# Graph convolution with batch normalisation followed by top-two routed expert feed-forward

A Trainium2 kernel in raw Bass, and a series of changes to it. Each change is traced through the code, then its result is given.

The kernel runs one instruction stream per engine and orders them only by counted semaphores. The tensor engine multiplies fp16 high and low halves in three passes into PSUM banks, the scalar engine evacuates banks and makes most of the high halves, the vector engine makes the low halves and the statistics, and the pool engine cuts weights, takes inverse roots and scatters rows by indirect DMA. The work goes through adjacency preparation, 16 tiles of 512 tokens of graph convolution, routing in two halves, a shared feed-forward and 78 routed tiles of 256 rows. Buffers come in pairs indexed by `u`, and several semaphores start with `RING` = 2 credits, so that a wait for `t + 1` speaks of tile t - 2 and a wait for `t + 1 + RING` of tile t. At some waits `wait_alone` issues the wait and then an increment of a separate counter.

## The inputs

The reference program's inputs, by name, type and shape:

~~~text
x: float32 [8, 1024, 128]
adj: float32 [1024, 1024]
L0_gnn_W1: float32 [256, 128]
L0_gnn_b1: float32 [256]
L0_gnn_g1: float32 [256]
L0_gnn_be1: float32 [256]
L0_gnn_W2: float32 [128, 256]
L0_gnn_b2: float32 [128]
L0_gnn_g2: float32 [128]
L0_gnn_be2: float32 [128]
L0_ffn_Wr: float32 [128, 8]
L0_ffn_W1s: float32 [128, 512]
L0_ffn_b1s: float32 [512]
L0_ffn_W2s: float32 [512, 128]
L0_ffn_b2s: float32 [128]
L0_ffn_W1p: float32 [8, 128, 512]
L0_ffn_b1p: float32 [8, 512]
L0_ffn_W2p: float32 [8, 512, 128]
L0_ffn_b2p: float32 [8, 128]
~~~

## The kernel

This version passes the check below. Parts that the changes do not touch are left out, as marked.

~~~python
import concourse.bass as bass
from concourse import mybir
from contextlib import ExitStack
P = 128
D = 128
NODES = 1024
BATCH = 8
TOK = BATCH * NODES
CH = NODES // P
BLK = TOK // P
H = 256
HG = H // P
F = 512
FC = F // P
E = 8
T = 512
NT = TOK // T
BT = T // P
HALVES = 2
HB = BLK // HALVES
HT = NT // HALVES
TR = 256
RB = TR // P
TILES = (2 * TOK // HALVES + E * (TR - 1)) // TR
NR = HALVES * TILES
ROW = D + 2
SKIP = 1 << 20
WSCALE = 256.0
EPS = 1e-5
BIG = 3.0e38
VEC = dict(b1=(0, HG), g1=(2, HG), be1=(4, HG), b2=(6, 1), g2=(7, 1), be2=(8, 1), b1s=(9, FC), b1p=(13, E * FC))
NVEC = 13 + E * FC
def build(nc, x, adj, W1, b1, g1, be1, W2, b2, g2, be2, Wr, W1s, b1s, W2s, b2s, W1p, b1p, W2p, b2p, out):
    f32, f16, i32 = mybir.dt.float32, mybir.dt.float16, mybir.dt.int32
    ALU = mybir.AluOpType
    ACT = mybir.ActivationFunctionType
    AX = mybir.AxisListType
    ds = bass.ds
    def wait_alone(engine, semaphore, value, tick):
        engine.wait_ge(semaphore, value)
        engine.sem_inc(tick, 1)
    ctx = ExitStack()
    with ctx:
        def sb(name, cols, dt=f32, parts=P):
            return ctx.enter_context(nc.sbuf_tensor(name, [parts, cols], dt))
        def sem(name):
            return ctx.enter_context(nc.semaphore(name))
        xres = sb("xres", BLK * D)
        region1 = sb("region1", 16384)
        region2 = sb("region2", 16384)
# ... lines 51 to 91 left out
        GB = 8
# ... lines 93 to 131 left out
        bank = [ctx.enter_context(nc.psum_tensor(f"bank{n}", [P, 512], f32)) for n in range(8)]
        wsc = nc.dram_tensor("weights_cut", (E + 1, P, 2048), f16, kind="Internal").ap()
        xs = nc.dram_tensor("rows_by_expert", (NR * TR, ROW), f32, kind="Internal").ap()
        ys = nc.dram_tensor("rows_by_token", (2 * TOK, D), f32, kind="Internal").ap()
        small_loaded = sem("small_loaded")
        late_loaded, b2p_loaded = sem("late_loaded"), sem("b2p_loaded")
        adj_loaded = [sem(f"adj_loaded{c}") for c in range(CH)]
        x_loaded = [sem(f"x_loaded{b}") for b in range(BATCH)]
        pool_made = sem("pool_made")
        pool_pow = sem("pool_pow")
        act_tick, pool_tick = sem("act_tick"), sem("pool_tick")
        pow_in = sem("pow_in")
        dve = sem("dve")
        act_s = sem("act_s")
        w_raw = [sem(f"w_raw{u}") for u in range(2)]
        w_cut = sem("w_cut")
        w_chain = sem("w_chain")
        w_kept = [sem(f"w_kept{u}") for u in range(2)]
        wall_loaded = sem("wall_loaded")
        trash_stored = sem("trash_stored")
        prep_t = sem("prep_t")
        prep_hi = sem("prep_hi")
        prep_ready = sem("prep_ready")
        adj_eye = sem("adj_eye")
        at_t, at_hi_done, at_lo_done = sem("at_t"), sem("at_hi_done"), sem("at_lo_done")
        colsum_done = sem("colsum_done")
        rowsum_done = sem("rowsum_done")
        diagd_done = sem("diagd_done")
        dinv_in_psum = sem("dinv_in_psum")
        xn_f, xn_h, xn_l = sem("xn_f"), sem("xn_h"), sem("xn_l")
        agg_done, agg_f, agg_h, agg_l = sem("agg_done"), sem("agg_f"), sem("agg_h"), sem("agg_l")
        up1_done, up1_out = sem("up1_done"), sem("up1_out")
        bn_ready = sem("bn_ready")
        c_relu, c_hi, c_lo, c_mm, c_out, c_stat = (sem(n) for n in ("c_relu", "c_hi", "c_lo", "c_mm", "c_out", "c_stat"))
        y_done, y_t, x2_done = sem("y_done"), sem("y_t"), sem("x2_done")
        row_done, row_t, xt_f, xt_l, lg_done, lg_out = (
            sem(n) for n in ("row_done", "row_t", "xt_f", "xt_l", "lg_done", "lg_out"))
        exp_in, exp_done = sem("exp_in"), sem("exp_done")
        oh_ready, rank_done, route_ready = sem("oh_ready"), sem("rank_done"), sem("route_ready")
        dispatched = [sem(f"dispatched{s}") for s in range(HALVES)]
        stats_done, bias_in = sem("stats_done"), sem("bias_in")
        ids_read, hi_r, dest_made = sem("ids_read"), sem("hi_r"), sem("dest_made")
        up_done, gelu_done, lo_done, down_done, ffn_out = (
            sem(n) for n in ("up_done", "gelu_done", "lo_done", "down_done", "ffn_out"))
        xr_loaded = [sem(f"xr_loaded{u}") for u in range(2)]
        xr_t, xr_h, xr_l = sem("xr_t"), sem("xr_h"), sem("xr_l")
# ... lines 178 to 182 left out
        RING = 2
        block = ctx.enter_context(nc.Block())
        W1S, W1L, W2S, W2L = 0, 512, 1024, 1536
        NSH = NT * FC
        @block.sync
        def _(sp):
            def rows(v, n, at):
                sp.dma_start(vrows[at:at + n, :], v).then_inc(small_loaded, 16)
# ... lines 191 to 208 left out
            def raw(u, w1, w2):
                sp.dma_start(wraw[u][:, 0:F], w1).then_inc(w_raw[u], 16)
                sp.dma_start(wraw[u][:, F:2 * F].rearrange("p (c d) -> p c d", c=FC), w2).then_inc(w_raw[u], 16)
            def keep(u, e):
                sp.dma_start(wsc[ds(e, 1), :, :].rearrange("o p n -> (o p) n"), wcut[u]).then_inc(w_kept[u], 16)
# ... lines 214 to 216 left out
            with sp.Fori(0, E // 2) as i:
# ... lines 218 to 220 left out
                for u in range(2):
                    sp.wait_ge(w_cut, 2 * i + u + 2)
                    keep(u, 2 * i + u)
            sp.wait_ge(pool_made, 9)
            with sp.Fori(0, NR) as k:
                sp.dma_start(xs[ds(k * TR, TR), :].rearrange("(j p) n -> p j n", p=P),
# ... lines 227 to 231 left out
            def load_rows(u, g, use):
                sp.wait_ge(xr_t, use)
                sp.wait_ge(ids_read, use)
                sp.dma_start(xr[u].rearrange("p (j n) -> p j n", j=RB),
                             xs[ds(g * TR, TR), :].rearrange("(j p) n -> p j n", p=P)).then_inc(xr_loaded[u], 16)
            sp.wait_ge(x2_done, NT + RING)
            sp.dma_start(b2p_rep, b2p.rearrange("(o e) d -> o (e d)", o=1).broadcast_to((P, E * D))).then_inc(b2p_loaded, 16)
            sp.wait_ge(dispatched[0], 16 * 2 * HB)
# ... lines 240 to 254 left out
            def load_y(u, n):
                for k in range(2):
                    sp.dma_start(yload[u][k].rearrange("p (b d) -> p b d", b=GB),
                                 ys[ds(k * TOK + n * GB * P, GB * P), :].rearrange("(b p) d -> p b d", p=P)).then_inc(y_loaded[u], 16)
            def store(n):
                sp.dma_start(out[ds(n * GB * P, GB * P), :].rearrange("(b p) d -> p b d", p=P),
                             xres[:, ds(n * GB * D, GB * D)].rearrange("p (b d) -> p b d", b=GB)).then_inc(stored, 16)
# ... lines 262 to 274 left out
        def _(pool):
            pool.memset(ident[:, :], 0.0).then_inc(pool_made, 1)
            pool.memset(before16[:, :], 1.0).then_inc(pool_made, 1)
            pool.wait_ge(pool_made, 2)
            pool.affine_select(out=ident[:, :], in_=ident[:, :], compare_op=ALU.not_equal, fill=1.0,
                               base=0, pattern=[[-1, P]], channel_multiplier=1).then_inc(pool_made, 1)
            pool.affine_select(out=before16[:, :], in_=before16[:, :], compare_op=ALU.is_gt, fill=0.0,
                               base=0, pattern=[[1, P]], channel_multiplier=-1).then_inc(pool_made, 1)
            pool.memset(onesf[:, :], 1.0)
            pool.memset(ones16[:, :], 1.0)
            pool.memset(ones_hb[:, :], 1.0)
            pool.memset(mhalf[:, :], -0.5).then_inc(pool_made, 1)
            pool.iota(desc8[:, :], [[-1, E]], base=E, channel_multiplier=0, allow_small_or_imprecise_dtypes=True)
            pool.iota(asc8[:, :], [[1, E]], base=0, channel_multiplier=0, allow_small_or_imprecise_dtypes=True)
            pool.iota(tile_at[:, :], [[TR, TILES]], base=0, channel_multiplier=0,
                      allow_small_or_imprecise_dtypes=True).then_inc(pool_made, 1)
            pool.memset(trash[:, :], 0.0).then_inc(pool_made, 1)
            pool.wait_ge(pool_made, 7)
            tv = trash[:, :].rearrange("p (j n) -> p j n", j=RB)
            pool.iota(tv[:, :, D:D + 1].bitcast(i32), [[P, RB], [0, 1]], base=SKIP, channel_multiplier=1).then_inc(pool_made, 1)
            pool.memset(tv[:, :, D + 1:D + 2], -1.0).then_inc(pool_made, 1)
            def inverse_root(o, v, n, turn):
                pool.wait_ge(pow_in, turn)
                pool.tensor_tensor(o, v, mhalf[:, 0:n], ALU.pow).then_inc(pool_pow, 1)
            inverse_root(dinv[:, :], diag[:, :], CH, 1)
            for b in range(BATCH):
                inverse_root(rstd[:, b * CH:(b + 1) * CH], sm2[:, b * CH:(b + 1) * CH], CH, b + 2)
            pool.iota(ids[:, :], [[P, BLK]], base=0, channel_multiplier=1).then_inc(pool_made, 1)
            def cut(u, turn, kept):
                v = wraw[u].rearrange("p (w f) -> p w f", w=2)
                parts = wcut[u].rearrange("p (w s f) -> p w s f", w=2, s=2)
                wait_alone(pool, w_raw[u], 32 * turn, pool_tick)
                pool.tensor_scalar(v, v, WSCALE, None, ALU.mult).then_inc(w_chain, 1)
                if kept is not None:
                    pool.wait_ge(w_kept[u], kept)
                return v, parts
            def cut2(u, v, parts, c):
                wait_alone(pool, w_chain, c + 1, pool_tick)
                pool.tensor_copy(parts[:, :, 0, :], v).then_inc(w_chain, 1)
                pool.wait_ge(w_chain, c + 2)
                pool.tensor_tensor(parts[:, :, 1, :], v, parts[:, :, 0, :], ALU.subtract).then_inc(w_cut, 1)
            v, parts = cut(0, 1, None)
            cut2(0, v, parts, 0)
            v, parts = cut(0, 2, 16)
            cut2(0, v, parts, 2)
            v, parts = cut(1, 1, None)
            cut2(1, v, parts, 4)
            with pool.Fori(1, E // 2) as i:
                for u in range(2):
                    v, parts = cut(u, i + (2 if u == 0 else 1), 16 * i + (16 if u == 0 else 0))
                    cut2(u, v, parts, 4 * i + 2 * u + 2)
            inverse_root(bna[:, 0:HG], bnv[:, 0:HG], HG, BATCH + 2)
            with pool.Fori(0, NT // 2) as i:
                for u in range(2):
                    pool.wait_ge(c_relu, 2 * (2 * i + u) + 2)
                    wait_alone(pool, c_mm, 2 * i + u + 1, pool_tick)
                    pool.tensor_copy(hr_hi[u], hr[u]).then_inc(c_hi, 1)
            inverse_root(bna[:, HG:HG + 1], bnv[:, HG:HG + 1], 1, BATCH + 3)
            Q = BLK // 4
            for q in range(4):
                inverse_root(rstd[:, q * Q:(q + 1) * Q], sm2[:, q * Q:(q + 1) * Q], Q, BATCH + 4 + q)
            pool.wait_ge(trash_stored, 16 * NR)
            for s in range(HALVES):
                pool.wait_ge(route_ready, s + 1)
                for n in range(HB):
                    for k in range(2):
                        blk = s * HB + n
                        pool.indirect_dma_start(xs, bass.IndirectOffsetOnAxis(idx[k][:, blk:blk + 1], 0),
                                                pay[s][:, n * ROW:(n + 1) * ROW], None).then_inc(dispatched[s], 16)
            with pool.Fori(0, NR // 2) as i:
                for u in range(2):
                    wait_alone(pool, ffn_out, 2 * i + u + 1 + NT + RING, pool_tick)
                    for j in range(RB):
                        pool.indirect_dma_start(ys, bass.IndirectOffsetOnAxis(rdest[u][:, j:j + 1], 0),
                                                yr[u][:, j * D:(j + 1) * D], None,
                                                bounds_check=2 * TOK - 1, oob_is_err=False).then_inc(returned[u], 16)
        @block.scalar
        def _(act):
            act.sem_inc(c_out, RING)
            act.sem_inc(gelu_done, FC)
            act.wait_ge(prep_t, 1)
            nc.scalar.activation(vec[:, :], bank[7][:, 0:NVEC], ACT.Copy).then_inc(prep_hi, 1)
            nc.scalar.activation(w1t_hi[:, :], bank[6][:, 0:H], ACT.Copy, scale=WSCALE).then_inc(prep_hi, 1)
            nc.scalar.activation(w2t_hi[:, :], bank[6][:, H:2 * H], ACT.Copy, scale=WSCALE).then_inc(prep_hi, 1)
            atv = at_hi.rearrange("p (m n) -> p m n", m=CH)
            for c in range(CH):
                act.wait_ge(adj_eye, c + 1)
                if c:
                    act.wait_ge(rowsum_done, c)
                nc.scalar.activation(junk, adjn[:, c * NODES:(c + 1) * NODES], ACT.Copy,
                                     accum_out=rsum[:, c:c + 1]).then_inc(rowsum_done, 1)
                for h in range(2):
                    act.wait_ge(at_t, 2 * c + h + 1)
                    nc.scalar.activation(atv[:, 4 * h:4 * h + 4, c * P:(c + 1) * P],
                                         bank[2 * (c % 2) + h][:, :].rearrange("p (m n) -> p m n", m=4),
                                         ACT.Copy).then_inc(at_hi_done, 1)
            act.wait_ge(dinv_in_psum, 1)
            for h in range(2):
                nc.scalar.activation(dinvrow[:, h * T:(h + 1) * T], bank[5 + h][:, :], ACT.Copy).then_inc(act_s, 1)
            def xn_high(b):
                wait_alone(act, xn_f, b + 1, act_tick)
                nc.scalar.activation(xn_hi[:, ds(b * NODES, NODES)], xnf, ACT.Copy).then_inc(xn_h, 1)
            def agg_high(u, t):
                act.wait_ge(agg_f, t + 1)
                nc.scalar.activation(agg_hi[u], aggf[u], ACT.Copy).then_inc(agg_h, 1)
            def hidden_out(u, t):
                for g in range(HG):
                    wait_alone(act, up1_done, 2 * t + g + 1, act_tick)
                    nc.scalar.activation(hpre[:, ds(g * TOK + t * T, T)], bank[2 + 2 * u + g][:, :], ACT.Identity,
                                         bias=vec[:, g:g + 1], scale=1.0 / WSCALE).then_inc(up1_out, 1)
            xn_high(0)
            agg_high(0, 0)
            with act.Fori(0, BATCH - 1) as b:
                xn_high(b + 1)
                agg_high(1, 2 * b + 1)
                hidden_out(0, 2 * b)
                agg_high(0, 2 * b + 2)
                hidden_out(1, 2 * b + 1)
            agg_high(1, NT - 1)
            hidden_out(0, NT - 2)
            hidden_out(1, NT - 1)
            act.wait_ge(bn_ready, 1)
            def relu(u, t):
                wait_alone(act, c_lo, t + 1, act_tick)
                for g in range(HG):
                    nc.scalar.activation(hr[u][:, g * T:(g + 1) * T], hpre[:, ds(g * TOK + t * T, T)], ACT.Relu,
                                         bias=bnc[:, g:g + 1], scale=bna[:, g:g + 1]).then_inc(c_relu, 1)
            def second_out(u, t):
                wait_alone(act, c_mm, t + 1 + RING, act_tick)
                nc.scalar.activation(out2[:, ds(t * T, T)], bank[u][:, :], ACT.Identity,
                                     bias=vec[:, 6:7], scale=1.0 / WSCALE).then_inc(c_out, 1)
            relu(0, 0)
            with act.Fori(0, NT // 2 - 1) as i:
                relu(1, 2 * i + 1)
                second_out(0, 2 * i)
                relu(0, 2 * i + 2)
                second_out(1, 2 * i + 1)
            relu(1, NT - 1)
            second_out(0, NT - 2)
            second_out(1, NT - 1)
            act.wait_ge(bn_ready, 2)
            with act.Fori(0, NT // 4) as q:
                for k in range(4):
                    wait_alone(act, y_t, 4 * q + k + 1, act_tick)
                    nc.scalar.activation(ybuf[k % 2], out2[:, ds((4 * q + k) * T, T)], ACT.Identity,
                                         bias=bnc[:, HG:HG + 1], scale=bna[:, HG:HG + 1]).then_inc(y_done, 1)
            for s in range(HALVES):
                with act.Fori(0, HT // 2) as i:
                    for u in range(2):
                        t = s * HT + 2 * i + u
                        wait_alone(act, row_t, t + 1, act_tick)
                        nc.scalar.activation(xt_hi[:, ds(t * T, T)], bank[2 + u][:, :], ACT.Copy)
                        act.wait_ge(lg_done, t + 1)
                        nc.scalar.activation(xt32[u], bank[2 + u][:, :], ACT.Copy).then_inc(xt_f, 1)
                act.wait_ge(exp_in, s + 1)
                nc.scalar.activation(rt[3], rt[2], ACT.Exp).then_inc(exp_done, 1)
            def gelu_shared(u, t, c):
                act.wait_ge(up_done, FC * t + c + 1)
                act.wait_ge(lo_done, FC * t + c + 1)
                nc.scalar.activation(h32[:, c * T:(c + 1) * T], bank[c][:, :], ACT.Gelu,
                                     bias=vec[:, VEC["b1s"][0] + c:VEC["b1s"][0] + c + 1], scale=1.0 / WSCALE)
                nc.scalar.activation(h_hi[u][:, c * T:(c + 1) * T], bank[c][:, :], ACT.Gelu,
                                     bias=vec[:, VEC["b1s"][0] + c:VEC["b1s"][0] + c + 1],
                                     scale=1.0 / WSCALE).then_inc(gelu_done, 1)
# ... lines 439 to 441 left out
                    for c in range(FC):
                        gelu_shared(u, 2 * i + u, c)
            def row_high(u, g):
                act.wait_ge(xr_t, g + 1)
                nc.scalar.activation(xr_hi[u], bank[6 + u][:, 0:TR], ACT.Copy).then_inc(xr_h, 1)
            def gelu_routed(u, g):
                e = act.value_load(tile_e[0:1, ds(g, 1)], min_val=0, max_val=E - 1)
                for c in range(FC):
                    act.wait_ge(up_done, NSH + FC * g + c + 1)
                    wait_alone(act, lo_done, NSH + FC * g + c + 1, act_tick)
                    nc.scalar.activation(h32[:, c * TR:(c + 1) * TR], bank[c][:, 0:TR], ACT.Gelu,
                                         bias=vec[:, ds(e * FC + VEC["b1p"][0] + c, 1)],
                                         scale=1.0 / WSCALE).then_inc(gelu_done, 1)
            act.wait_ge(lo_done, NSH + FC)
            row_high(0, 0)
            row_high(1, 1)
            gelu_routed(0, 0)
            with act.Fori(0, NR // 2 - 1) as i:
                for u in range(2):
# ... lines 461 to 464 left out
        def _(v):
            count = [0]
            def link(ins, base=None):
                count[0] += 1
                ins.then_inc(dve, 1)
                v.wait_ge(dve, count[0] if base is None else base + count[0])
            tt, ts, stt = nc.vector.tensor_tensor, nc.vector.tensor_scalar, nc.vector.scalar_tensor_tensor
            v.sem_inc(lo_done, FC)
            for ring in (c_lo, x2_done, xt_l, lg_out, ffn_out, xr_l):
                v.sem_inc(ring, RING)
            v.wait_ge(prep_hi, 3)
            stt(w1t_lo[:, :], bank[6][:, 0:H], WSCALE, w1t_hi[:, :], ALU.mult, ALU.subtract)
            stt(w2t_lo[:, :], bank[6][:, H:2 * H], WSCALE, w2t_hi[:, :], ALU.mult, ALU.subtract).then_inc(prep_ready, 1)
            def at_low(c):
                lov = at_lo.rearrange("p (m n) -> p m n", m=CH)
                hiv = at_hi.rearrange("p (m n) -> p m n", m=CH)
                for h in range(2):
                    v.wait_ge(at_hi_done, 2 * c + h + 1)
                    tt(lov[:, 4 * h:4 * h + 4, c * P:(c + 1) * P],
                       bank[2 * (c % 2) + h][:, :].rearrange("p (m n) -> p m n", m=4),
                       hiv[:, 4 * h:4 * h + 4, c * P:(c + 1) * P], ALU.subtract).then_inc(at_lo_done, 1)
            v.wait_ge(pool_made, 3)
            for c in range(CH):
                dblk = adjn[:, c * NODES + c * P:c * NODES + (c + 1) * P]
                v.wait_ge(adj_loaded[c], 16)
                tt(dblk, dblk, ident[:, :], ALU.add).then_inc(adj_eye, 1)
                v.wait_ge(adj_eye, c + 1)
                link(stt(junkd, dblk, 1.0, ident[:, :], ALU.mult, ALU.mult, accum_out=diag[:, c:c + 1]))
                if c:
                    at_low(c - 1)
            at_low(CH - 1)
            v.wait_ge(rowsum_done, CH)
            v.wait_ge(colsum_done, 1)
            link(tt(rsum[:, :], rsum[:, :], bank[4][:, 0:CH], ALU.add))
            tt(diag[:, :], rsum[:, :], diag[:, :], ALU.subtract).then_inc(pow_in, 1)
            def variance(b0, n, base=None):
                sv = st[:, :].rearrange("p (b s) -> p b s", s=6)[:, b0:b0 + n, :]
                w = slice(b0, b0 + n)
                tt(msum[:, w], sv[:, :, 1], sv[:, :, 4], ALU.add)
                tt(sm2[:, w], sv[:, :, 2], sv[:, :, 5], ALU.add)
                link(tt(sdiff[:, w], sv[:, :, 1], sv[:, :, 4], ALU.subtract), base)
                ts(mean[:, w], msum[:, w], 0.5, None, ALU.mult)
                link(stt(sdiff[:, w], sdiff[:, w], D / 4.0, sdiff[:, w], ALU.mult, ALU.mult), base)
                link(tt(sm2[:, w], sm2[:, w], sdiff[:, w], ALU.add), base)
                ts(sm2[:, w], sm2[:, w], 1.0 / D, EPS, ALU.mult, ALU.add).then_inc(pow_in, 1)
# ... lines 510 to 522 left out
            def normalise(b):
                for j in range(CH):
                    n = b * CH + j
                    ins = ts(xnf[:, j * D:(j + 1) * D], xres[:, ds(n * D, D)], mean[:, ds(n, 1)], rstd[:, ds(n, 1)],
                             ALU.subtract, ALU.mult)
                ins.then_inc(xn_f, 1)
                v.wait_ge(xn_h, b + 1)
                tt(xn_lo[:, ds(b * NODES, NODES)], xnf, xn_hi[:, ds(b * NODES, NODES)], ALU.subtract).then_inc(xn_l, 1)
            def agg_low(u, t, wait_free):
                v.wait_ge(agg_done, t + 1)
                if wait_free:
                    v.wait_ge(up1_done, 2 * t - 2)
                tt(aggf[u], bank[u][:, :], dinvrow[:, u * T:(u + 1) * T], ALU.mult).then_inc(agg_f, 1)
                v.wait_ge(agg_h, t + 1)
                tt(agg_lo[u], aggf[u], agg_hi[u], ALU.subtract).then_inc(agg_l, 1)
            def hidden_stats(t):
                v.wait_ge(up1_out, 2 * t + 2)
                for g in range(HG):
                    ins = nc.vector.bn_stats(st_bn[:, ds((g * NT + t) * 6, 6)], hpre[:, ds(g * TOK + t * T, T)])
                return ins
# ... lines 543 to 566 left out
            def c_low(u, t):
                v.wait_ge(c_hi, t + 1)
                tt(hr_lo[u], hr[u], hr_hi[u], ALU.subtract).then_inc(c_lo, 1)
            def c_stats(t):
                v.wait_ge(c_out, t + 1 + RING)
                return nc.vector.bn_stats(st_bn[:, ds(t * 6, 6)], out2[:, ds(t * T, T)])
            c_low(0, 0)
# ... lines 574 to 587 left out
            for q in range(4):
                with v.Fori(0, 2) as i:
                    for u in range(2):
                        t = 4 * q + 2 * i + u
                        v.wait_ge(y_t, t + 1 + RING)
                        tile = xres[:, ds(t * T, T)]
                        tt(tile, tile, bank[u][:, :], ALU.add).then_inc(x2_done, 1)
                        v.wait_ge(x2_done, t + 1 + RING)
                        for j in range(BT):
                            ins = nc.vector.bn_stats(st[:, ds((t * BT + j) * 6, 6)], xres[:, ds(t * T + j * D, D)])
                        ins.then_inc(stats_done, 1)
                v.wait_ge(stats_done, 4 * (q + 1))
                variance(q * BLK // 4, BLK // 4)
            def rows_out(s, t, tl):
                for j in range(BT):
                    n = t * BT + j
                    ins = ts(pay[s][:, ds((tl * BT + j) * ROW, D)], xres[:, ds(n * D, D)], mean[:, ds(n, 1)], rstd[:, ds(n, 1)],
                             ALU.subtract, ALU.mult)
                ins.then_inc(row_done, 1)
            def rows_low(u, t, tl):
                v.wait_ge(xt_f, t + 1)
                tt(xt_lo[:, ds(t * T, T)], bank[2 + u][:, :], xt_hi[:, ds(t * T, T)], ALU.subtract).then_inc(xt_l, 1)
                v.wait_ge(lg_done, t + 1 + RING)
                return nc.vector.tensor_copy(rt[0][:, ds(tl * BT * E, BT * E)], bank[4 + u][:, 0:BT * E]).then_inc(lg_out, 1)
            def eb(ap):
                return ap.rearrange("p (b o) -> p b o", o=1).broadcast_to((P, HB, E))
            def be(ap):
                return ap.rearrange("p (o e) -> p o e", o=1).broadcast_to((P, HB, E))
            def three(ap):
                return ap.rearrange("p (b e) -> p b e", e=E)
            reduce = nc.vector.tensor_reduce
            for s in range(HALVES):
                v.wait_ge(pool_pow, BATCH + 3 + 2 * (s + 1))
                if s == 0:
                    v.wait_ge(pool_made, 10)
                    v.wait_ge(w_kept[0], 16 * (1 + E // 2))
                    v.wait_ge(w_kept[1], 16 * (E // 2))
# ... lines 625 to 631 left out
                rows_low(1, s * HT + HT - 1, HT - 1)
                v.wait_ge(lg_out, s * HT + HT + RING)
                L, Z, X, EX = rt[0], rt[1], rt[2], rt[3]
                oh1, oh2 = rt[4], rt[5]
# ... lines 636 to 700 left out
            def shared_low(u, t, c):
                v.wait_ge(gelu_done, FC * (t + 1) + c + 1)
                tt(h_lo[u][:, c * T:(c + 1) * T], h32[:, c * T:(c + 1) * T], h_hi[u][:, c * T:(c + 1) * T],
                   ALU.subtract).then_inc(lo_done, 1)
            def shared_out(u, t):
                tile = xres[:, ds(t * T, T)]
                tv = tile.rearrange("p (j d) -> p j d", j=BT)
                tt(tv, tv, b2s_rep[:, :].rearrange("p (o d) -> p o d", o=1).broadcast_to((P, BT, D)), ALU.add).then_inc(bias_in, 1)
                v.wait_ge(bias_in, t + 1)
                v.wait_ge(down_done, t + 1 + RING)
                stt(tile, bank[4 + u][:, :], 1.0 / WSCALE, tile, ALU.mult, ALU.add).then_inc(ffn_out, 1)
            v.wait_ge(late_loaded, 32)
            for c in range(FC):
# ... lines 714 to 722 left out
            shared_out(1, NT - 1)
            def row_low(u, g, turn):
                v.wait_ge(xr_loaded[u], 16 * turn)
                xv = xr[u].rearrange("p (j n) -> p j n", j=RB)
                ts(rflag[u], xv[:, :, D + 1], tile_f[:, ds(g, 1)], float(TOK), ALU.is_equal, ALU.mult).then_inc(dest_made, 1)
                v.wait_ge(xr_h, g + 1)
                tt(xr_lo[u], bank[6 + u][:, 0:TR], xr_hi[u], ALU.subtract).then_inc(xr_l, 1)
                v.wait_ge(dest_made, g + 1)
                tt(dest_all[:, ds(g * RB, RB)], rflag[u], xv[:, :, D].bitcast(i32), ALU.add).then_inc(ids_read, 1)
            def routed_cut(u, g):
                for c in range(0, FC, 2):
                    w = slice(c * TR, (c + 2) * TR)
                    v.wait_ge(gelu_done, NSH + FC * (g + 1) + c + 2)
                    v.wait_ge(down_done, NT + g + 1)
                    nc.vector.tensor_copy(h_hi[u][:, w], h32[:, w]).then_inc(hi_r, 1)
                    v.wait_ge(hi_r, 2 * g + c // 2 + 1)
                    tt(h_lo[u][:, w], h32[:, w], h_hi[u][:, w], ALU.subtract).then_inc(lo_done, 2)
            def routed_out(u, g, free):
                e = v.value_load(tile_e[0:1, ds(g, 1)], min_val=0, max_val=E - 1)
                if free is not None:
                    v.wait_ge(returned[u], free)
                nc.vector.tensor_copy(rdest[u], dest_all[:, ds(g * RB, RB)])
                v.wait_ge(down_done, NT + g + 1 + RING)
                yv = yr[u].rearrange("p (j d) -> p j d", j=RB)
                stt(yv, bank[4 + u][:, 0:TR].rearrange("p (j d) -> p j d", j=RB), 1.0 / WSCALE,
                    b2p_rep[:, ds(e * D, D)].rearrange("p (o d) -> p o d", o=1).broadcast_to((P, RB, D)),
                    ALU.mult, ALU.add).then_inc(ffn_out, 1)
            v.wait_ge(route_ready, HALVES)
            v.wait_ge(b2p_loaded, 16)
# ... lines 752 to 766 left out
            routed_out(1, NR - 1, 16 * RB * (NR // 2 - 1))
            def combine(u, n, turn):
                v.wait_ge(y_loaded[u], 32 * turn)
                for k, done in enumerate((y_used, combined)):
                    for j in range(GB):
                        blk = n * GB + j
                        acc = xres[:, ds(blk * D, D)]
                        ins = stt(acc, yload[u][k][:, j * D:(j + 1) * D], wgt[k][:, ds(blk, 1)], acc, ALU.mult, ALU.add)
                    ins.then_inc(done, 1)
                    if k == 0:
                        v.wait_ge(y_used, n + 1)
# ... lines 778 to 781 left out
        def _(pe):
# ... lines 783 to 785 left out
            def three_pass(o, l, r, start, stop, last_inc=None):
                (lh, ll), (rh, rl) = l, r
                mm(o, lh, rh, start=start, stop=False)
                mm(o, lh, rl, start=False, stop=False)
                return mm(o, ll, rh, start=False, stop=stop)
            pe.wait_ge(small_loaded, 16 * 10)
            pe.wait_ge(pool_made, 5)
            transpose(bank[7][:, 0:NVEC], vrows[0:NVEC, :], ident[0:NVEC, 0:NVEC])
            for g in range(HG):
# ... lines 795 to 816 left out
            def aggregate(u, b, t, free):
                pe.wait_ge(xn_l, b + 1)
                if free is not None:
                    pe.wait_ge(agg_f, free)
                for m in range(CH):
                    l = (xn_hi[:, ds((b * CH + m) * D, D)], xn_lo[:, ds((b * CH + m) * D, D)])
                    w = slice(m * NODES + u * T, m * NODES + (u + 1) * T)
                    ins = three_pass(bank[u][:, :], l, (at_hi[:, w], at_lo[:, w]), m == 0, m == CH - 1)
                ins.then_inc(agg_done, 1)
            def first_product(u, t, free):
                pe.wait_ge(agg_l, t + 1)
                if free is not None:
                    pe.wait_ge(up1_out, free)
                for g in range(HG):
                    w = slice(g * P, (g + 1) * P)
                    three_pass(bank[2 + 2 * u + g][:, :], (w1t_hi[:, w], w1t_lo[:, w]), (agg_hi[u], agg_lo[u]),
                               True, True).then_inc(up1_done, 1)
            pe.wait_ge(at_lo_done, 2 * CH)
            pe.wait_ge(act_s, 2)
# ... lines 836 to 848 left out
            with pe.Fori(0, NT // 2) as i:
                for u in range(2):
                    t = 2 * i + u
                    pe.wait_ge(c_lo, t + 1 + RING)
                    pe.wait_ge(c_out, t + 1)
                    for g in range(HG):
                        w = slice(g * P, (g + 1) * P)
                        r = (hr_hi[u][:, g * T:(g + 1) * T], hr_lo[u][:, g * T:(g + 1) * T])
                        ins = three_pass(bank[u][:, :], (w2t_hi[:, w], w2t_lo[:, w]), r, g == 0, g == HG - 1)
                    ins.then_inc(c_mm, 1)
            with pe.Fori(0, NT // 2) as i:
                for u in range(2):
# ... lines 861 to 863 left out
                    for j in range(BT):
                        ins = transpose(bank[u][:, j * P:(j + 1) * P], ybuf[u][:, j * P:(j + 1) * P], ident[:, :])
                    ins.then_inc(y_t, 1)
            pe.wait_ge(late_loaded, 32)
            def rows_t(s, u, t, tl):
                pe.wait_ge(row_done, t + 1)
                pe.wait_ge(xt_l, t + 1)
                for j in range(BT):
                    ins = transpose(bank[2 + u][:, j * P:(j + 1) * P], pay[s][:, (tl * BT + j) * ROW:(tl * BT + j) * ROW + D], ident[:, :])
                ins.then_inc(row_t, 1)
            def logits(u, t):
                pe.wait_ge(xt_f, t + 1)
                pe.wait_ge(lg_out, t + 1)
                for j in range(BT):
                    ins = mm(bank[4 + u][:, j * E:(j + 1) * E], xt32[u][:, j * P:(j + 1) * P], wr_sb[:, :], start=True, stop=True)
                ins.then_inc(lg_done, 1)
            for s in range(HALVES):
                rows_t(s, 0, s * HT, 0)
# ... lines 882 to 890 left out
            SW = E * 2048
            def shared_up(t):
                for c in range(FC):
                    pe.wait_ge(gelu_done, FC * t + c + 1)
                    a, b_ = SW + W1S + c * P, SW + W1L + c * P
                    three_pass(bank[c][:, :], (wall[:, a:a + P], wall[:, b_:b_ + P]),
                               (xt_hi[:, ds(t * T, T)], xt_lo[:, ds(t * T, T)]), True, True).then_inc(up_done, 1)
            def shared_down(u, t):
                pe.wait_ge(lo_done, FC * (t + 2))
                pe.wait_ge(ffn_out, t + 1)
                for j in range(BT):
                    for c in range(FC):
                        l = tuple(h[:, c * T + j * P:c * T + (j + 1) * P] for h in (h_hi[u], h_lo[u]))
                        a, b_ = SW + W2S + c * D, SW + W2L + c * D
                        ins = three_pass(bank[4 + u][:, j * D:(j + 1) * D], l, (wall[:, a:a + D], wall[:, b_:b_ + D]),
                                         c == 0, c == FC - 1)
                ins.then_inc(down_done, 1)
            pe.wait_ge(x2_done, NT + RING)
            pe.wait_ge(xt_l, NT + RING)
            pe.wait_ge(lg_out, NT + RING)
            shared_up(0)
            with pe.Fori(0, NT // 2 - 1) as i:
# ... lines 913 to 917 left out
            shared_down(1, NT - 1)
            def routed_t(u, g, turn):
                pe.wait_ge(xr_loaded[u], 16 * turn)
                pe.wait_ge(xr_l, g + 1)
                for j in range(RB):
                    ins = transpose(bank[6 + u][:, j * P:(j + 1) * P], xr[u][:, j * ROW:j * ROW + D], ident[:, :])
                ins.then_inc(xr_t, 1)
            def routed_up(u, g):
                e = pe.value_load(tile_e[0:1, ds(g, 1)], min_val=0, max_val=E - 1)
                pe.wait_ge(xr_l, g + 1 + RING)
                for c in range(FC):
                    pe.wait_ge(gelu_done, NSH + FC * g + c + 1)
                    l = (wall[:, ds(e * 2048 + W1S + c * P, P)], wall[:, ds(e * 2048 + W1L + c * P, P)])
                    three_pass(bank[c][:, 0:TR], l, (xr_hi[u], xr_lo[u]), True, True).then_inc(up_done, 1)
            def routed_down(u, g):
                e = pe.value_load(tile_e[0:1, ds(g, 1)], min_val=0, max_val=E - 1)
                pe.wait_ge(lo_done, NSH + FC * (g + 2))
                pe.wait_ge(ffn_out, NT + g + 1)
                for j in range(RB):
                    for c in range(FC):
                        l = tuple(h[:, c * TR + j * P:c * TR + (j + 1) * P] for h in (h_hi[u], h_lo[u]))
                        r = (wall[:, ds(e * 2048 + W2S + c * D, D)], wall[:, ds(e * 2048 + W2L + c * D, D)])
                        ins = three_pass(bank[4 + u][:, j * D:(j + 1) * D], l, r, c == 0, c == FC - 1)
                ins.then_inc(down_done, 1)
# ... lines 942 to 953 left out
INS = ["x", "adj"] + [f"L0_gnn_{n}" for n in ("W1", "b1", "g1", "be1", "W2", "b2", "g2", "be2")] + \
      [f"L0_ffn_{n}" for n in ("Wr", "W1s", "b1s", "W2s", "b2s", "W1p", "b1p", "W2p", "b2p")]
def kernel(**inputs):
# ... lines 957 to 962 left out
    for name in INS:
        a = np.ascontiguousarray(inputs[name])
        arrays[f"in_{name}"] = a
        args.append(nc.dram_tensor(f"in_{name}", a.shape, _mybir.dt.from_np(a.dtype), kind="ExternalInput").ap())
    out = nc.dram_tensor("result", (TOK, D), _mybir.dt.float32, kind="ExternalOutput").ap()
# ... lines 968 to 971 left out
~~~

## The check

Each version is built for the chip and then run in the instruction-level simulator with its race detector on. The run must end, and the outputs must be finite and agree with the reference within bounds. A version can fail by a data race (a PSUM bank conflict among them), a semaphore race, a deadlock, NaN or inf, wrong values, a read of memory that it has not written, or a refusal by the build. The simulator fills memory that was never written with NaN and refuses most reads of bytes that still belong to an earlier tile.

## Change 1, to the kernel above

~~~diff
--- before.py
+++ after.py
@@ -415,7 +415,7 @@
             act.wait_ge(bn_ready, 2)
             with act.Fori(0, NT // 4) as q:
                 for k in range(4):
-                    wait_alone(act, y_t, 4 * q + k + 1, act_tick)
+                    wait_alone(act, y_t, 4 * q + k + 1, prep_hi)
                     nc.scalar.activation(ybuf[k % 2], out2[:, ds((4 * q + k) * T, T)], ACT.Identity,
                                          bias=bnc[:, HG:HG + 1], scale=bna[:, HG:HG + 1]).then_inc(y_done, 1)
             for s in range(HALVES):
~~~

The wait on `y_t` before the activation into `ybuf` now increments `prep_hi` after it where it used to increment `act_tick`. Two things are to be checked: whether every wait on `prep_hi` can be met only after the three activations into `vec`, `w1t_hi` and `w2t_hi` have finished, and whether the activation into `ybuf[k % 2]` starts only after `y_t` reaches `4 * q + k + 1`.

The activations into `vec`, `w1t_hi` and `w2t_hi` each carry `.then_inc(prep_hi, 1)`, so their completions bring the count to 3. The vector engine passes `v.wait_ge(prep_hi, 3)` before its first `.then_inc(adj_eye, 1)`, and the scalar engine passes `act.wait_ge(adj_eye, c + 1)` eight times before it reaches the `ybuf` loop. The 4 x 4 = 16 new increments therefore start from a 3 that the three completions made, and raise it to 19. A wait for 3 or less is met by those completions and not by the new increments.

`wait_alone` issues `engine.wait_ge(semaphore, value)` first, then the increment, and the activation follows on the same stream. The target of the increment does not enter the wait. With t = 4q + k, the vector engine counts tile t as finished at `t + 1 + RING`, so `t + 1` means that the transposes of tile t - 2, the last readers of `ybuf[k % 2]`, have ended. The activation is held by exactly that value.

Verdict: it passes the check.

Result: the version passed the check.

## Change 2, to the kernel above

~~~diff
--- before.py
+++ after.py
@@ -327,7 +327,7 @@
             with pool.Fori(0, NT // 2) as i:
                 for u in range(2):
                     pool.wait_ge(c_relu, 2 * (2 * i + u) + 2)
-                    wait_alone(pool, c_mm, 2 * i + u + 1, pool_tick)
+                    wait_alone(pool, c_mm, 2 * i + u + 1, pool_made)
                     pool.tensor_copy(hr_hi[u], hr[u]).then_inc(c_hi, 1)
             inverse_root(bna[:, HG:HG + 1], bnv[:, HG:HG + 1], 1, BATCH + 3)
             Q = BLK // 4
~~~

In the loop that fills `hr_hi`, the increment after the wait on `c_mm` now goes to `pool_made` instead of `pool_tick`. Two things are to be checked: whether the vector engine's wait for `pool_made` at 10 implies that the `iota` into `ids` has finished, and whether each `tensor_copy` into `hr_hi[u]` is still held by both `c_relu` and `c_mm`.

The pool stream adds ten to `pool_made` before this loop: two memsets, two `affine_select`, `mhalf`, `tile_at`, `trash`, two fills of `tv`, and the `iota` into `ids` as the tenth. Behind that `iota`, `cut(0, 1, None)` issues a `tensor_scalar` counted in `w_chain`, and `cut2(0, v, parts, 0)` waits for `w_chain` at 1. The Trainium skill (GPSIMD Engine Reference) has each core start an instruction after its share of the one before, and an instruction complete when all eight cores are done. So `w_chain` at 1 puts the `iota` behind it. The 16 new increments come later and lift the count from 10 to 26; the value 10 still includes `ids`.

In the loop `pool.wait_ge(c_relu, 2 * (2 * i + u) + 2)` comes first, and needs two activations for each of the tiles 0 to t, t = 2i + u. Then `wait_alone` issues the wait for `c_mm` at t + 1, which with `RING` credits frees `hr_hi[u]` from tile t - 2. The increment and the `tensor_copy` stand behind both waits.

Verdict: it passes the check.

Result: the version passed the check.

## Change 3, to the kernel above

~~~diff
--- before.py
+++ after.py
@@ -422,7 +422,7 @@
                 with act.Fori(0, HT // 2) as i:
                     for u in range(2):
                         t = s * HT + 2 * i + u
-                        wait_alone(act, row_t, t + 1, act_tick)
+                        wait_alone(act, row_t, t + 1, prep_hi)
                         nc.scalar.activation(xt_hi[:, ds(t * T, T)], bank[2 + u][:, :], ACT.Copy)
                         act.wait_ge(lg_done, t + 1)
                         nc.scalar.activation(xt32[u], bank[2 + u][:, :], ACT.Copy).then_inc(xt_f, 1)
@@ -448,7 +448,7 @@
                 e = act.value_load(tile_e[0:1, ds(g, 1)], min_val=0, max_val=E - 1)
                 for c in range(FC):
                     act.wait_ge(up_done, NSH + FC * g + c + 1)
-                    wait_alone(act, lo_done, NSH + FC * g + c + 1, act_tick)
+                    wait_alone(act, lo_done, NSH + FC * g + c + 1, prep_hi)
                     nc.scalar.activation(h32[:, c * TR:(c + 1) * TR], bank[c][:, 0:TR], ACT.Gelu,
                                          bias=vec[:, ds(e * FC + VEC["b1p"][0] + c, 1)],
                                          scale=1.0 / WSCALE).then_inc(gelu_done, 1)
~~~

The increments after the `row_t` wait before `xt_hi` and after the `lo_done` wait in `gelu_routed` now go to `prep_hi` instead of `act_tick`. Two things are to be checked: whether the wait for `prep_hi` at 3 is met only by the three preparation activations, and whether the activation into `h32` in `gelu_routed` is held by both `up_done` and `lo_done`.

`prep_hi` gets its first three counts from the completions of the activations into `vec`, `w1t_hi` and `w2t_hi`. The vector engine raises `adj_eye` only behind `v.wait_ge(prep_hi, 3)`, and the scalar engine waits for `adj_eye` in each of its eight adjacency trips, long before the `row_t` loop. The new increments, 16 for `row_t` and 78 x 4 = 312 in `gelu_routed`, thus fall on a count already at 3. The wait for 3 is met by the three activations alone.

In `gelu_routed` the stream holds `act.wait_ge(up_done, NSH + FC * g + c + 1)`, then the wait for `lo_done`, then the increment, then the activation. With `NSH` = 64, `up_done` says that chunk c of tile g is in `bank[c]`. `lo_done` starts with 4 credits and gains 4 per tile, so 64 + 4g + c + 1 says that chunk c of tile g - 1 has been read from `h32`; for g = 0 the earlier wait for `NSH + FC` covers all 64 shared chunks. Both waits precede the write.

Verdict: it passes the check.

Result: the version passed the check.

## Change 4, to the kernel above

This one passes the check and is taken as given; a later change starts from it.

~~~diff
--- before.py
+++ after.py
@@ -379,7 +379,7 @@
                 nc.scalar.activation(agg_hi[u], aggf[u], ACT.Copy).then_inc(agg_h, 1)
             def hidden_out(u, t):
                 for g in range(HG):
-                    wait_alone(act, up1_done, 2 * t + g + 1, act_tick)
+                    act.wait_ge(up1_done, 2 * t + g + 1)
                     nc.scalar.activation(hpre[:, ds(g * TOK + t * T, T)], bank[2 + 2 * u + g][:, :], ACT.Identity,
                                          bias=vec[:, g:g + 1], scale=1.0 / WSCALE).then_inc(up1_out, 1)
             xn_high(0)
~~~

## Change 5, on top of change 3

~~~diff
--- before.py
+++ after.py
@@ -36,9 +36,9 @@
     ACT = mybir.ActivationFunctionType
     AX = mybir.AxisListType
     ds = bass.ds
-    def wait_alone(engine, semaphore, value, tick):
+    def wait_alone(engine, semaphore, value, own):
         engine.wait_ge(semaphore, value)
-        engine.sem_inc(tick, 1)
+        engine.wait_ge(own, 1)
     ctx = ExitStack()
     with ctx:
         def sb(name, cols, dt=f32, parts=P):
@@ -139,7 +139,6 @@
         x_loaded = [sem(f"x_loaded{b}") for b in range(BATCH)]
         pool_made = sem("pool_made")
         pool_pow = sem("pool_pow")
-        act_tick, pool_tick = sem("act_tick"), sem("pool_tick")
         pow_in = sem("pow_in")
         dve = sem("dve")
         act_s = sem("act_s")
@@ -303,13 +302,13 @@
             def cut(u, turn, kept):
                 v = wraw[u].rearrange("p (w f) -> p w f", w=2)
                 parts = wcut[u].rearrange("p (w s f) -> p w s f", w=2, s=2)
-                wait_alone(pool, w_raw[u], 32 * turn, pool_tick)
+                wait_alone(pool, w_raw[u], 32 * turn, pool_made)
                 pool.tensor_scalar(v, v, WSCALE, None, ALU.mult).then_inc(w_chain, 1)
                 if kept is not None:
                     pool.wait_ge(w_kept[u], kept)
                 return v, parts
             def cut2(u, v, parts, c):
-                wait_alone(pool, w_chain, c + 1, pool_tick)
+                wait_alone(pool, w_chain, c + 1, pool_made)
                 pool.tensor_copy(parts[:, :, 0, :], v).then_inc(w_chain, 1)
                 pool.wait_ge(w_chain, c + 2)
                 pool.tensor_tensor(parts[:, :, 1, :], v, parts[:, :, 0, :], ALU.subtract).then_inc(w_cut, 1)
@@ -327,7 +326,7 @@
             with pool.Fori(0, NT // 2) as i:
                 for u in range(2):
                     pool.wait_ge(c_relu, 2 * (2 * i + u) + 2)
-                    wait_alone(pool, c_mm, 2 * i + u + 1, pool_tick)
+                    wait_alone(pool, c_mm, 2 * i + u + 1, pool_made)
                     pool.tensor_copy(hr_hi[u], hr[u]).then_inc(c_hi, 1)
             inverse_root(bna[:, HG:HG + 1], bnv[:, HG:HG + 1], 1, BATCH + 3)
             Q = BLK // 4
@@ -343,7 +342,7 @@
                                                 pay[s][:, n * ROW:(n + 1) * ROW], None).then_inc(dispatched[s], 16)
             with pool.Fori(0, NR // 2) as i:
                 for u in range(2):
-                    wait_alone(pool, ffn_out, 2 * i + u + 1 + NT + RING, pool_tick)
+                    pool.wait_ge(ffn_out, 2 * i + u + 1 + NT + RING)
                     for j in range(RB):
                         pool.indirect_dma_start(ys, bass.IndirectOffsetOnAxis(rdest[u][:, j:j + 1], 0),
                                                 yr[u][:, j * D:(j + 1) * D], None,
@@ -372,14 +371,14 @@
             for h in range(2):
                 nc.scalar.activation(dinvrow[:, h * T:(h + 1) * T], bank[5 + h][:, :], ACT.Copy).then_inc(act_s, 1)
             def xn_high(b):
-                wait_alone(act, xn_f, b + 1, act_tick)
+                wait_alone(act, xn_f, b + 1, prep_hi)
                 nc.scalar.activation(xn_hi[:, ds(b * NODES, NODES)], xnf, ACT.Copy).then_inc(xn_h, 1)
             def agg_high(u, t):
                 act.wait_ge(agg_f, t + 1)
                 nc.scalar.activation(agg_hi[u], aggf[u], ACT.Copy).then_inc(agg_h, 1)
             def hidden_out(u, t):
                 for g in range(HG):
-                    wait_alone(act, up1_done, 2 * t + g + 1, act_tick)
+                    wait_alone(act, up1_done, 2 * t + g + 1, prep_hi)
                     nc.scalar.activation(hpre[:, ds(g * TOK + t * T, T)], bank[2 + 2 * u + g][:, :], ACT.Identity,
                                          bias=vec[:, g:g + 1], scale=1.0 / WSCALE).then_inc(up1_out, 1)
             xn_high(0)
@@ -395,12 +394,12 @@
             hidden_out(1, NT - 1)
             act.wait_ge(bn_ready, 1)
             def relu(u, t):
-                wait_alone(act, c_lo, t + 1, act_tick)
+                wait_alone(act, c_lo, t + 1, prep_hi)
                 for g in range(HG):
                     nc.scalar.activation(hr[u][:, g * T:(g + 1) * T], hpre[:, ds(g * TOK + t * T, T)], ACT.Relu,
                                          bias=bnc[:, g:g + 1], scale=bna[:, g:g + 1]).then_inc(c_relu, 1)
             def second_out(u, t):
-                wait_alone(act, c_mm, t + 1 + RING, act_tick)
+                wait_alone(act, c_mm, t + 1 + RING, prep_hi)
                 nc.scalar.activation(out2[:, ds(t * T, T)], bank[u][:, :], ACT.Identity,
                                      bias=vec[:, 6:7], scale=1.0 / WSCALE).then_inc(c_out, 1)
             relu(0, 0)
@@ -415,7 +414,7 @@
             act.wait_ge(bn_ready, 2)
             with act.Fori(0, NT // 4) as q:
                 for k in range(4):
-                    wait_alone(act, y_t, 4 * q + k + 1, act_tick)
+                    wait_alone(act, y_t, 4 * q + k + 1, prep_hi)
                     nc.scalar.activation(ybuf[k % 2], out2[:, ds((4 * q + k) * T, T)], ACT.Identity,
                                          bias=bnc[:, HG:HG + 1], scale=bna[:, HG:HG + 1]).then_inc(y_done, 1)
             for s in range(HALVES):
~~~

`wait_alone` now follows its wait with a second wait for an own semaphore at 1, `prep_hi` or `pool_made`; `act_tick` and `pool_tick` are deleted, and the pool's `ffn_out` wait becomes plain. Two things are to be checked: whether `prep_hi` and `pool_made` reach 1 without needing anything behind those waits, and whether the plain `ffn_out` wait holds every `indirect_dma_start` reading `rdest[u]` and `yr[u]`.

The first scalar call of `wait_alone` is in `xn_high(0)`. Ahead of it the scalar stream issues the three activations that raise `prep_hi` and passes `act.wait_ge(adj_eye, c + 1)`, while the vector engine raises `adj_eye` only behind `v.wait_ge(prep_hi, 3)`. So `prep_hi` stands at 3 when the first wait for 1 is met. On the pool, `pool.wait_ge(pool_made, 7)` precedes the first `cut`, so `pool_made` is at least 7 there. Counts only rise, so the second wait passes at once everywhere, and the first still carries its own value.

`ffn_out` begins with `RING` = 2, gains one per shared tile, 16 in all, and one per `routed_out`. For g = 2i + u the plain wait asks for g + 1 + `NT` + `RING`, the count made by the `stt` that writes `yr[u]` for tile g. The copy into `rdest[u]` stands before that `stt` on the vector queue, a strict FIFO, and the change does not touch that order. The wait precedes both `indirect_dma_start` calls on the pool stream, so both issue behind it.

Verdict: it passes the check.

Result: the version passed the check.

## Change 6, on top of change 4

This one passes the check and is taken as given; later changes start from it.

~~~diff
--- before.py
+++ after.py
@@ -139,7 +139,6 @@
         x_loaded = [sem(f"x_loaded{b}") for b in range(BATCH)]
         pool_made = sem("pool_made")
         pool_pow = sem("pool_pow")
-        act_tick, pool_tick = sem("act_tick"), sem("pool_tick")
         pow_in = sem("pow_in")
         dve = sem("dve")
         act_s = sem("act_s")
@@ -303,13 +302,13 @@
             def cut(u, turn, kept):
                 v = wraw[u].rearrange("p (w f) -> p w f", w=2)
                 parts = wcut[u].rearrange("p (w s f) -> p w s f", w=2, s=2)
-                wait_alone(pool, w_raw[u], 32 * turn, pool_tick)
+                pool.wait_ge(w_raw[u], 32 * turn)
                 pool.tensor_scalar(v, v, WSCALE, None, ALU.mult).then_inc(w_chain, 1)
                 if kept is not None:
                     pool.wait_ge(w_kept[u], kept)
                 return v, parts
             def cut2(u, v, parts, c):
-                wait_alone(pool, w_chain, c + 1, pool_tick)
+                pool.wait_ge(w_chain, c + 1)
                 pool.tensor_copy(parts[:, :, 0, :], v).then_inc(w_chain, 1)
                 pool.wait_ge(w_chain, c + 2)
                 pool.tensor_tensor(parts[:, :, 1, :], v, parts[:, :, 0, :], ALU.subtract).then_inc(w_cut, 1)
@@ -327,7 +326,7 @@
             with pool.Fori(0, NT // 2) as i:
                 for u in range(2):
                     pool.wait_ge(c_relu, 2 * (2 * i + u) + 2)
-                    wait_alone(pool, c_mm, 2 * i + u + 1, pool_tick)
+                    pool.wait_ge(c_mm, 2 * i + u + 1)
                     pool.tensor_copy(hr_hi[u], hr[u]).then_inc(c_hi, 1)
             inverse_root(bna[:, HG:HG + 1], bnv[:, HG:HG + 1], 1, BATCH + 3)
             Q = BLK // 4
@@ -343,7 +342,7 @@
                                                 pay[s][:, n * ROW:(n + 1) * ROW], None).then_inc(dispatched[s], 16)
             with pool.Fori(0, NR // 2) as i:
                 for u in range(2):
-                    wait_alone(pool, ffn_out, 2 * i + u + 1 + NT + RING, pool_tick)
+                    pool.wait_ge(ffn_out, 2 * i + u + 1 + NT + RING)
                     for j in range(RB):
                         pool.indirect_dma_start(ys, bass.IndirectOffsetOnAxis(rdest[u][:, j:j + 1], 0),
                                                 yr[u][:, j * D:(j + 1) * D], None,
@@ -372,7 +371,7 @@
             for h in range(2):
                 nc.scalar.activation(dinvrow[:, h * T:(h + 1) * T], bank[5 + h][:, :], ACT.Copy).then_inc(act_s, 1)
             def xn_high(b):
-                wait_alone(act, xn_f, b + 1, act_tick)
+                act.wait_ge(xn_f, b + 1)
                 nc.scalar.activation(xn_hi[:, ds(b * NODES, NODES)], xnf, ACT.Copy).then_inc(xn_h, 1)
             def agg_high(u, t):
                 act.wait_ge(agg_f, t + 1)
@@ -395,12 +394,12 @@
             hidden_out(1, NT - 1)
             act.wait_ge(bn_ready, 1)
             def relu(u, t):
-                wait_alone(act, c_lo, t + 1, act_tick)
+                act.wait_ge(c_lo, t + 1)
                 for g in range(HG):
                     nc.scalar.activation(hr[u][:, g * T:(g + 1) * T], hpre[:, ds(g * TOK + t * T, T)], ACT.Relu,
                                          bias=bnc[:, g:g + 1], scale=bna[:, g:g + 1]).then_inc(c_relu, 1)
             def second_out(u, t):
-                wait_alone(act, c_mm, t + 1 + RING, act_tick)
+                act.wait_ge(c_mm, t + 1 + RING)
                 nc.scalar.activation(out2[:, ds(t * T, T)], bank[u][:, :], ACT.Identity,
                                      bias=vec[:, 6:7], scale=1.0 / WSCALE).then_inc(c_out, 1)
             relu(0, 0)
@@ -415,14 +414,14 @@
             act.wait_ge(bn_ready, 2)
             with act.Fori(0, NT // 4) as q:
                 for k in range(4):
-                    wait_alone(act, y_t, 4 * q + k + 1, act_tick)
+                    act.wait_ge(y_t, 4 * q + k + 1)
                     nc.scalar.activation(ybuf[k % 2], out2[:, ds((4 * q + k) * T, T)], ACT.Identity,
                                          bias=bnc[:, HG:HG + 1], scale=bna[:, HG:HG + 1]).then_inc(y_done, 1)
             for s in range(HALVES):
                 with act.Fori(0, HT // 2) as i:
                     for u in range(2):
                         t = s * HT + 2 * i + u
-                        wait_alone(act, row_t, t + 1, act_tick)
+                        act.wait_ge(row_t, t + 1)
                         nc.scalar.activation(xt_hi[:, ds(t * T, T)], bank[2 + u][:, :], ACT.Copy)
                         act.wait_ge(lg_done, t + 1)
                         nc.scalar.activation(xt32[u], bank[2 + u][:, :], ACT.Copy).then_inc(xt_f, 1)
@@ -448,7 +447,7 @@
                 e = act.value_load(tile_e[0:1, ds(g, 1)], min_val=0, max_val=E - 1)
                 for c in range(FC):
                     act.wait_ge(up_done, NSH + FC * g + c + 1)
-                    wait_alone(act, lo_done, NSH + FC * g + c + 1, act_tick)
+                    act.wait_ge(lo_done, NSH + FC * g + c + 1)
                     nc.scalar.activation(h32[:, c * TR:(c + 1) * TR], bank[c][:, 0:TR], ACT.Gelu,
                                          bias=vec[:, ds(e * FC + VEC["b1p"][0] + c, 1)],
                                          scale=1.0 / WSCALE).then_inc(gelu_done, 1)
~~~

## Change 7, on top of change 6

~~~diff
--- before.py
+++ after.py
@@ -36,9 +36,6 @@
     ACT = mybir.ActivationFunctionType
     AX = mybir.AxisListType
     ds = bass.ds
-    def wait_alone(engine, semaphore, value, tick):
-        engine.wait_ge(semaphore, value)
-        engine.sem_inc(tick, 1)
     ctx = ExitStack()
     with ctx:
         def sb(name, cols, dt=f32, parts=P):
@@ -488,7 +485,7 @@
                 v.wait_ge(adj_loaded[c], 16)
                 tt(dblk, dblk, ident[:, :], ALU.add).then_inc(adj_eye, 1)
                 v.wait_ge(adj_eye, c + 1)
-                link(stt(junkd, dblk, 1.0, ident[:, :], ALU.mult, ALU.mult, accum_out=diag[:, c:c + 1]))
+                stt(junkd, dblk, 1.0, ident[:, :], ALU.mult, ALU.mult, accum_out=diag[:, c:c + 1])
                 if c:
                     at_low(c - 1)
             at_low(CH - 1)
~~~

The unused `wait_alone` is deleted, and the `stt` that writes `junkd` and `diag` no longer goes through `link`, so it neither increments `dve` nor is followed by a wait. Two things are to be checked: whether every write of `junkd` and `diag` is ordered before the next access of the same bytes, and whether later `link` waits on `dve` match the increments made.

Each trip of the adjacency loop issues `tt(dblk, dblk, ident[:, :], ALU.add).then_inc(adj_eye, 1)`, then `v.wait_ge(adj_eye, c + 1)`, then the `stt`. Between the `stt` of trip c - 1 and that of trip c there is thus the `tt` of trip c, and a wait for its completion. The vector queue is a strict FIFO, so a met wait for the `tt` covers the `stt` ahead of it, and the Trainium skill (VectorE: DVE Perf Modes) has one intervening operation clear stale data. So the earlier `junkd` write is finished first. `diag` gets a separate column per trip. It is next read in `tt(diag[:, :], rsum[:, :], diag[:, :], ALU.subtract)`, behind the four operations of `at_low(6)` and `at_low(CH - 1)` and behind the linked `rsum` sum, whose completion is waited for.

`link` holds both sides of its tally: `count[0] += 1` and `ins.then_inc(dve, 1)` happen in one call. Eight calls fewer lower both by 8. The `rsum` sum is now call 1, waits for `dve` at 1, and makes that 1 itself; each later call adds one to both, and a call with `base` waits for `base + count[0]`, which falls by the same 8.

Verdict: it passes the check.

Result: the version passed the check.
